# A change to a kernel

A Trainium2 kernel in raw Bass. Each change is traced through the code before it is run; then its result is given, and at the end why.

## The kernel

This version passes the check below. Parts that the changes do not touch are left out, as marked.

~~~python
import concourse.bass as bass
from concourse import mybir
from contextlib import ExitStack
P = 128
UNROLL = 4
PEEL = 12
LN_EPS = 1e-5
DEG_EPS = 1e-6
def pipeline(eng, count, lag, step, peel=PEEL, until=None, later=None):
    whole = count // UNROLL
    for n in range(peel):
        step(n, n % UNROLL)
    for first, end, do in ((peel, whole * UNROLL, step),) if until is None else ((peel, until, step), (until, whole * UNROLL, later)):
        with eng.Fori(first // UNROLL, end // UNROLL) as g:
            for u in range(UNROLL):
                do(g * UNROLL + u, u)
    for n in range(whole * UNROLL, count + lag):
        do(n, n % UNROLL)
def for_more(eng, first, end, step):
    with eng.Fori(first // UNROLL, end // UNROLL) as g:
        for u in range(UNROLL):
            step(g * UNROLL + u, u)
def live(n, lag, count):
    return not isinstance(n, int) or 0 <= n - lag < count
def reused(eng, done, m, depth, per=1):
    if not isinstance(m, int) or m >= depth:
        eng.wait_ge(done, (m - depth + 1) * per)
def build(nc, x, adj, W_rel, b_rel, W_root, g_gamma, g_beta, Wr, br, W1, b1, W2, b2, f_gamma, f_beta,
          W_t, b_t, W_h, theta, router_w, w1, w2, w3, out):
    F32 = mybir.dt.float32
    ACT = mybir.ActivationFunctionType
    ALU = mybir.AluOpType
    AX = mybir.AxisListType
    B, S, D = x.shape
    T = S // P
    NT = B * T
    E, _, F = W1.shape
    FC = F // P
    K = 2
    H = w1.shape[1]
    HC = -(-H // P)
    HL = H - (HC - 1) * P
    BLOCKS = 2
    NTB = NT // BLOCKS
    NGB = NTB * K + E
    NG = BLOCKS * NGB
    ROW = D + 4
    NOWHERE = 1.0e6
    CAPACITY = float(-(-B * S * 5 // (4 * E)))
    ctx = ExitStack()
    with ctx:
        def sb(name, shape, dt=F32):
            return ctx.enter_context(nc.sbuf_tensor(name, shape, dt))
        def pb(name, shape):
            return ctx.enter_context(nc.psum_tensor(name, shape, F32))
        def sem(name):
            return ctx.enter_context(nc.semaphore(name))
        def dram(name, shape, dt=F32):
            return nc.dram_tensor(name, shape, dt, kind="Internal").ap()
        adjT_dram = dram("adjT_dram", (B, P, T * S))
        X = sb("X", [P, NT, D])
        X0T = sb("X0T", [D, B * S])
        tok_sum = sb("tok_sum", [D, B])
        deg = sb("deg", [P, NT])
        bias1 = sb("bias1", [P, NT])
        rstd1 = sb("rstd1", [P, NT])
        ident = sb("ident", [P, P])
        hold = sb("hold", [1, 1])
        half = sb("half", [P, NT])
        NROW = 2 + 16 + 8
        rows = sb("rows", [NROW, D])
        cols = sb("cols", [D, NROW])
        Wg = sb("Wg", [D, 2, D])
        brel = sb("brel", [P, D])
        ones = sb("ones", [P, P])
        one_S = sb("one_S", [P, P])
        Wr_sb = sb("Wr_sb", [D, E])
        br_b = sb("br_b", [P, E])
        b2_sb = sb("b2_sb", [E, D])
        fgam = sb("fgam", [P, D])
        fbet = sb("fbet", [P, D])
        rank_e = sb("rank_e", [P, E])
        wk = sb("wk", [P, B, K])
        eidx = sb("eidx", [P, B, K], mybir.dt.int32)
        b1s = sb("b1s", [P, B, K, FC])
        b2b = sb("b2b", [P, B, D])
        rv = [sb(f"rv{i}", [P, B]) for i in range(8)]
        r8 = [sb(f"r8_{i}", [P, E]) for i in range(3)]
        oh = sb("oh", [P, B, K, E])
        wd8 = sb("wd8", [E, B])
        b2w = sb("b2w", [B, D])
        b2w_dram = dram("b2w_dram", (B, D))
        Wc = sb("Wc", [D, 3, D])
        bt_row = sb("bt_row", [1, D])
        norm = sb("norm", [P, NT])
        w1T = sb("w1T", [D, E, H])
        w3T = sb("w3T", [D, E, H])
        w2T = sb("w2T", [P, E, HC, D])
        bias3 = sb("bias3", [P, NT])
        rstd3 = sb("rstd3", [P, NT])
        tri = sb("tri", [P, P])
        etab = sb("etab", [P, NG])
        etab_i = sb("etab_i", [1, NG + 8, 2], mybir.dt.int32)
        gidx = sb("gidx", [P, NGB])
        tok_id = sb("tok_id", [P, NT])
        pad_row = sb("pad_row", [P, ROW])
        slots_dram = dram("slots_dram", (NG * P, ROW))
        y_dram = dram("y_dram", (K * NT * P, D))
        dispatch_i = sb("dispatch_i", [P, 4, K], mybir.dt.int32)
        scatter_i = sb("scatter_i", [P, 4], mybir.dt.int32)
        isk1 = sb("isk1", [P, 4, 1])
        gate = sb("gate", [P, NG])
        dest = sb("dest", [P, NG])
        padd = sb("padd", [P, 2])
        W1b = sb("W1b", [P, 4, K, F])
        W2b = sb("W2b", [P, 4, K, FC, D])
        gT = sb("gT", [P, 2, K, FC, S])
        xb = sb("xb", [P, 4, T, D])
        yb = sb("yb", [P, 4, T, D])
        xbeta = sb("xbeta", [P, 4, T, D])
        AJ = sb("AJ", [P, 4, T, S])
        AT = sb("AT", [P, 4, T, S])
        mv = sb("mv", [P, 4, T, 2])
        st = sb("st", [P, 2, T, 6])
        nm = sb("nm", [P, 4, T])
        nb = sb("nb", [P, 4, T])
        ab = sb("ab", [P, 4, 2, T])
        nm1 = sb("nm1", [P, 2, T])
        q = sb("q", [P, 4, 2, T])
        x0 = sb("x0", [P, 2, T, D])
        z = sb("z", [P, 2, T, D])
        xx = sb("xx", [P, 4, T, D])
        hT = sb("hT", [D, 4, S])
        hrel = sb("hrel", [P, 2, T, D + 1])
        cv = sb("cv", [P, 2, T, D])
        mv1 = sb("mv1", [P, 2, T, 2])
        st1 = sb("st1", [P, 2, T, 6])
        q1 = sb("q1", [P, 2, T])
        xp = sb("xp", [P, 2, T, D])
        PS = pb("PS", [P, 8, 512])
        ps = [PS[:, i] for i in range(8)]
        ps_at, ps_cv, ps_z, ps_hr, ps_xp = ps[0:2], ps[2:4], ps[4:6], ps[6], ps[7]
        gflat = gT[:].rearrange("p a k c s -> p (a k c s)")
        wflat = W1b[:].rearrange("p a k f -> p (a k f)")
        W13 = 2 * HC * P
        big = [gflat, wflat, W2b[:].rearrange("p a k c d -> p (a k c d)")]
        small = [t[:].rearrange("p a t c -> p (a t c)") for t in (xb, yb, xbeta)]
        per_big, per_small = 8 * S // W13, 4 * T * D // H
        w13_raw = [big[e // per_big][:, e % per_big * W13:(e % per_big + 1) * W13] for e in range(min(E, 3 * per_big))]
        w13_raw += [b2b[:].rearrange("p b c -> p (b c)")[:, i * W13:(i + 1) * W13] for i in range(E - len(w13_raw))]
        w2_raw = [small[e // per_small][:, e % per_small * H:(e % per_small + 1) * H] for e in range(E)]
        turned = hT[:].rearrange("p (a b) s -> p a (b s)", a=2)
        het = gflat[:, 0:1024].rearrange("p (a t c) -> p a t c", a=4, t=T)
        th = gflat[:, 1024:2048].rearrange("p (a t c) -> p a t c", a=4, t=T)
        dd = wflat[:, 0:512].rearrange("p (a t c) -> p a t c", a=2, t=T)
        oo = wflat[:, 512:1024].rearrange("p (a t c) -> p a t c", a=2, t=T)
        mn = wflat[:, 1024:1536].rearrange("p (a t c) -> p a t c", a=2, t=T)
        ee = wflat[:, 1536:2048].rearrange("p (a t c) -> p a t c", a=2, t=T)
        ajflat = AJ[:].rearrange("p a t s -> p (a t s)")
        rt = [ajflat[:, i * B * E:(i + 1) * B * E].rearrange("p (b e) -> p b e", e=E) for i in range(7)]
        b2flat = b2b[:].rearrange("p b c -> p (b c)")
        lgt = b2flat[:, 0:NT * E].rearrange("p (t e) -> p t e", e=E)
        SR = NT * E
        R_all = [b2flat[:, SR * (i + 1):SR * (i + 2)].rearrange("p (t e) -> p t e", e=E) for i in range(7)]
        x0flat = X0T[:]
        at = [0]
        def carve(*shape):
            n = 1
            for d in shape:
                n *= d
            v = x0flat[:, at[0]:at[0] + n]
            at[0] += n
            if len(shape) == 1:
                return v
            names = "abcd"[:len(shape)]
            return v.rearrange(f"p ({' '.join(names)}) -> p {' '.join(names)}", **dict(zip(names, shape)))
        XR = carve(4, ROW)
        XS = carve(4, ROW)
        xsT = carve(2, P)
        sg = carve(2, H)
        hh = carve(2, HC * P)
        hhT = carve(2, HC, P)
        YS = carve(4, D)
        pay = carve(NT, 4)
        slot = carve(NT, K)
        v_all = [carve(NT) for _ in range(8)]
        etmp = carve(NGB, E)
        cnt = [carve(E) for _ in range(6)]
        cnt_i = carve(E).bitcast(mybir.dt.int32)
        ya = AJ[:].rearrange("p a t s -> p a (t s)")
        ybb = AT[:].rearrange("p a t s -> p a (t s)")
        z_y1, z_y2, z_sum = ya[:, 0, 0:2 * D], ybb[:, 0, 0:2 * D], ya[:, 1, 0:2 * D]
        def tokens(t, m):
            return t[:, bass.ds(m * T, T), :]
        def tile(t, m):
            return t[:, bass.ds(m, 1), :].rearrange("p o c -> p (o c)")
        s_id = sem("s_id"); s_ones = sem("s_ones"); s_row = sem("s_row"); s_wg = sem("s_wg"); s_colp = sem("s_colp"); s_col = sem("s_col")
        x_in = [sem(f"x_in{i}") for i in range(4)]
        adj_in = [sem(f"adj_in{i}") for i in range(4)]
        at_ps = sem("at_ps"); at_sb = sem("at_sb"); at_out = [sem(f"at_out{i}") for i in range(4)]
        stat = sem("stat"); pow0 = sem("pow0"); q_rdy = sem("q_rdy")
        ab_a = sem("ab_a"); nb1 = sem("nb1"); f_nb = sem("f_nb"); c_nb = sem("c_nb"); c_nb3 = sem("c_nb3"); z_rdy = sem("z_rdy"); xx_rdy = sem("xx_rdy")
        z_ps = sem("z_ps"); hT_rdy = sem("hT_rdy"); hr_ps = sem("hr_ps"); hr_rdy = sem("hr_rdy")
        cv_ps = sem("cv_ps"); cv_bias = sem("cv_bias"); cv_read = sem("cv_read"); x1_rdy = sem("x1_rdy"); stat1 = sem("stat1"); q1_rdy = sem("q1_rdy"); pow1 = sem("pow1")
        xp_rdy = sem("xp_rdy"); xp_ps = sem("xp_ps"); xp_sb = sem("xp_sb")
        s_cst = sem("s_cst"); rlink = sem("rlink"); r_g = sem("r_g"); r_lg = sem("r_lg"); r_sub = sem("r_sub"); r_exp = sem("r_exp")
        r_wd8 = sem("r_wd8"); r_b2 = sem("r_b2"); r_b2w = sem("r_b2w"); r_b2d = sem("r_b2d"); r_b2b = sem("r_b2b"); r_done = sem("r_done"); r_eidx = sem("r_eidx")
        w_in = [sem(f"w_in{i}") for i in range(4)]
        f_h = sem("f_h"); f_g = sem("f_g"); f_y = sem("f_y"); f_xn = sem("f_xn"); f_xb = sem("f_xb"); f_xbeta = sem("f_xbeta")
        f_sum = sem("f_sum"); f_st = sem("f_st"); f_q = sem("f_q"); f_pow = sem("f_pow"); f_n = sem("f_n"); f_gm = sem("f_gm"); x2_rdy = sem("x2_rdy")
        s_wc = sem("s_wc"); c_deg = sem("c_deg"); c_norm = sem("c_norm")
        ws_in = sem("ws_in")
        wp_ps = sem("wp_ps"); wp_sb = sem("wp_sb")
        at_in = [sem(f"at_in{i}") for i in range(4)]
        c_st = sem("c_st"); c_q = sem("c_q"); c_pow = sem("c_pow"); c_z = sem("c_z"); c_zt = sem("c_zt"); c_xT = sem("c_xT"); c_p = sem("c_p")
        c_f1 = sem("c_f1"); c_pr = sem("c_pr"); c_hom = sem("c_hom"); c_o = sem("c_o"); c_mn = sem("c_mn"); c_exp = sem("c_exp")
        c_t2 = sem("c_t2"); x3_rdy = sem("x3_rdy"); c_st3 = sem("c_st3"); c_q3 = sem("c_q3"); c_pow3 = sem("c_pow3"); c_z3 = sem("c_z3");
        c_lgp = sem("c_lgp"); c_lg = sem("c_lg")
        qlink = sem("qlink"); q_sub = sem("q_sub"); q_exp = sem("q_exp"); q_M = sem("q_M"); q_rank = sem("q_rank"); q_read = sem("q_read"); q_done = sem("q_done")
        pad_out = sem("pad_out"); p_held = sem("p_held"); d_pad = sem("d_pad")
        d_row = sem("d_row"); d_sc = [sem(f"d_sc{i}") for i in range(4)]
        e_in = [sem(f"e_in{i}") for i in range(4)]
        e_xt = sem("e_xt"); e_xT = sem("e_xT"); e_is = sem("e_is"); e_gate = sem("e_gate"); e_dest = sem("e_dest"); e_h = sem("e_h"); e_silu = sem("e_silu"); e_hh = sem("e_hh")
        e_ht = sem("e_ht"); e_hT = sem("e_hT"); e_y = sem("e_y"); e_ys = sem("e_ys"); e_sc = [sem(f"e_sc{i}") for i in range(4)]
        o_in = [sem(f"o_in{i}") for i in range(4)]; o_b = sem("o_b"); o_out = [sem(f"o_out{i}") for i in range(4)]
        z_in = sem("z_in"); z_b = sem("z_b"); z_out = sem("z_out")
        block = ctx.enter_context(nc.Block())
        L_Z, L_ZT, L_HT, L_XX, L_AT, L_HREL, L_CONV, L_X1, L_XP, L_XPT = 1, 2, 3, 3, 4, 4, 5, 6, 7, 8
        LAG1 = L_XPT
        L_ADJ = 3
        L_STORE = L_ADJ + L_AT + 1
        L_Y, L_SUM, L_N, L_X2 = 1, 2, 4, 5
# ... lines 233 to 235 left out
        ROUTE = B // BLOCKS + 12
        assert ROUTE >= B // BLOCKS + M_LGC and ROUTE % UNROLL == 0
        GIVEN = NG - 2 * NTB
        N_XT, N_H, N_MUL, N_HT, N_Y, N_SC = 1, 2, 3, 4, 5, 6
        def tiles_beside(n):
            j = 2 * (n - ROUTE)
            return range(j, j + 2 if n < B + LAG4 - 1 else NTB)
# ... lines 243 to 248 left out
            def load_raw(e):
                for i, w in enumerate((w1, w3)):
                    raw = w13_raw[e][:, i * HC * P:(i + 1) * HC * P].rearrange("p (c d) -> p c d", c=HC)
                    sp.dma_start(raw[:, 0:HC - 1], w[e, 0:(HC - 1) * P].rearrange("(c p) d -> p c d", p=P)).then_inc(ws_in, 16)
                    sp.dma_start(raw[0:HL, HC - 1], w[e, (HC - 1) * P:H]).then_inc(ws_in, 16)
                sp.dma_start(w2_raw[e], w2[e]).then_inc(ws_in, 16)
# ... lines 255 to 287 left out
            def load_experts(n, u):
                if live(n, 0, B):
                    reused(sp, f_y, n, 4)
                    for k in range(K):
                        e = sp.value_load(eidx[0:1, bass.ds(n, 1), k:k + 1].rearrange("p b k -> p (b k)"), min_val=0, max_val=E - 1)
                        sp.dma_start(W1b[:, u, k], W1[bass.ds(e, 1)].rearrange("o d f -> d (o f)")).then_inc(w_in[u], 16)
                        sp.dma_start(W2b[:, u, k], W2[bass.ds(e, 1)].rearrange("o (c p) d -> p (o c) d", p=P)).then_inc(w_in[u], 16)
# ... lines 295 to 297 left out
            def load_adjT(n, u):
                reused(sp, c_hom, n, 4)
                sp.dma_start(AT[:, u].rearrange("p t i -> p (t i)"), adjT_dram[bass.ds(n, 1)].rearrange("o p f -> p (o f)")).then_inc(at_in[u], 16)
# ... lines 301 to 303 left out
            def load_slots(n, u):
                reused(sp, e_gate, n, 4, per=2)
                reused(sp, e_xt, n, 4)
                sp.dma_start(XS[:, u], slots_dram[bass.ds(n * P, P)]).then_inc(e_in[u], 16)
# ... lines 308 to 313 left out
            def load_slots_and_y(n, u):
                if u == 0:
                    if not isinstance(n, int) or n > GIVEN:
                        sp.wait_ge(z_b, (n - GIVEN) // 2)
                    for i, ybuf in enumerate((z_y1, z_y2)):
                        rows_of = bass.ds(n * (2 * P // 4) + (i * NT * P - GIVEN * (2 * P // 4)), 2 * P)
                        sp.dma_start(ybuf.rearrange("p (t c) -> p t c", c=D), y_dram[rows_of].rearrange("(t p) c -> p t c", p=P)).then_inc(z_in, 16)
                load_slots(n, u)
# ... lines 322 to 327 left out
            def load_y(n, u):
                if live(n, 0, NTB // 4):
                    if not isinstance(n, int) or n >= 4:
                        sp.wait_ge(o_out[u], (n - u) * 4)
                    sp.dma_start(ya[:, u].rearrange("p (t c) -> p t c", c=D), y_dram[bass.ds(n * 4 * P + NTB * P, 4 * P)].rearrange("(t p) c -> p t c", p=P)).then_inc(o_in[u], 16)
                    sp.dma_start(ybb[:, u].rearrange("p (t c) -> p t c", c=D), y_dram[bass.ds(n * 4 * P + (NTB + NT) * P, 4 * P)].rearrange("(t p) c -> p t c", p=P)).then_inc(o_in[u], 16)
            pipeline(sp, NTB // 4, 0, load_y, peel=4)
        @block.gpsimd
        def _(gp):
            gp.memset(ident[:], 0.0).then_inc(s_ones, 1)
            gp.memset(half[:], -0.5).then_inc(s_ones, 1)
            gp.memset(hrel[:, :, :, D:D + 1], 1.0).then_inc(s_ones, 1)
            gp.memset(ones[:], 1.0).then_inc(s_ones, 1)
            gp.memset(one_S[:], 1.0 / S).then_inc(s_ones, 1)
            gp.iota(rank_e[:], pattern=[[-1, E]], base=E, channel_multiplier=0, allow_small_or_imprecise_dtypes=True).then_inc(s_ones, 1)
            gp.wait_ge(s_ones, 6)
            gp.memset(pad_row[:], 0.0).then_inc(pad_out, 1)
# ... lines 345 to 347 left out
            gp.memset(padd[:], 0.0).then_inc(pad_out, 1)
            gp.iota(gidx[:], pattern=[[1, NGB]], base=0, channel_multiplier=0, allow_small_or_imprecise_dtypes=True).then_inc(pad_out, 1)
            gp.iota(tok_id[:], pattern=[[P, NT]], base=0, channel_multiplier=1, allow_small_or_imprecise_dtypes=True).then_inc(pad_out, 1)
            gp.affine_select(out=tri[:], in_=ones[:], compare_op=ALU.is_gt, fill=0.0, base=0,
                             pattern=[[1, P]], channel_multiplier=-1).then_inc(pad_out, 1)
            gp.affine_select(out=ident[:], in_=ident[:], compare_op=ALU.not_equal, fill=1.0, base=0,
                             pattern=[[-1, P]], channel_multiplier=1).then_inc(s_id, 1)
            def step(n, u):
                if live(n, 0, B):
# ... lines 357 to 359 left out
                    gp.wait_ge(pow0, n + 1)
                    gp.tensor_tensor(ab[:, u, 0], q[:, u, 0], ones[:, 0:T], ALU.add)
                    gp.tensor_tensor(ab[:, u, 1], q[:, u, 0], nm[:, u], ALU.mult).then_inc(ab_a, 1)
                m = n - L_X1
# ... lines 364 to 392 left out
            def held(done, value, before):
                if not isinstance(before, int) or before > 0:
                    gp.wait_ge(p_held, before)
                gp.wait_ge(done, value)
                gp.tensor_tensor(padd[:, 0:1], padd[:, 1:2], padd[:, 1:2], ALU.add).then_inc(p_held, 1)
            def dispatch(j, v, before=None):
                if before is None:
                    gp.wait_ge(d_row, j + 1)
                else:
                    held(d_row, j + 1, before)
                for k in range(K):
                    gp.indirect_dma_start(slots_dram, bass.IndirectOffsetOnAxis(ap=dispatch_i[:, v, k:k + 1].bitcast(mybir.dt.uint32), axis=0),
                                          XR[:, v], None).then_inc(d_sc[v], 16)
            def gnn1(n, u):
# ... lines 407 to 424 left out
            def give(n, u, before):
                m = n - N_SC
                if live(n, N_SC, NG):
                    v = (u - N_SC) % 4
                    gp.wait_ge(e_dest, m + 1)
                    held(e_ys, m + 1, before)
                    gp.indirect_dma_start(y_dram, bass.IndirectOffsetOnAxis(ap=scatter_i[:, v:v + 1].bitcast(mybir.dt.uint32), axis=0),
                                          YS[:, v], None, bounds_check=K * NT * P - 1, oob_is_err=False).then_inc(e_sc[v], 16)
            def give_and_dispatch(n, u):
                given = max(n - N_SC, 0) if isinstance(n, int) else n - N_SC
                sent = (n + 1) // 2 if isinstance(n, int) else (n - u) // 2 + (u + 1) // 2
                give(n, u, given + sent)
                if u % 2 == 0:
                    if isinstance(n, int):
                        dispatch(NTB + n // 2, u // 2, max(n - N_SC + 1, 0) + sent)
                    else:
                        dispatch((n - u) // 2 + (NTB + u // 2), u // 2, given + sent + 1)
            pipeline(gp, NG, N_SC, give_and_dispatch, until=2 * NTB, later=lambda n, u: give(n, u, n - N_SC + NTB))
        @block.scalar
        def _(act):
            act.wait_ge(s_colp, 1)
            act.activation(cols[:], ps_z[0][:, 0:NROW], ACT.Copy).then_inc(s_col, 1)
            act.wait_ge(s_col, 1)
            def step(n, u):
                m = n - L_XPT
                if live(n, L_XPT, B):
                    act.wait_ge(xp_ps, m + 1)
                    act.activation(X0T[:, bass.ds(m * S, S)], ps_xp[:, 0:S], ACT.Identity, accum_out=tok_sum[:, bass.ds(m, 1)]).then_inc(xp_sb, 1)
                m = n - L_XP
                if live(n, L_XP, B):
                    v = (u - L_XP) % 4
                    act.wait_ge(nb1, m + 1)
                    reused(act, xp_ps, m, 2)
                    for t in range(T):
                        last = act.activation(xp[:, v % 2, t], tile(X, m * T + t), ACT.Identity, scale=rstd1[:, bass.ds(m * T + t, 1)], bias=bias1[:, bass.ds(m * T + t, 1)])
                    last.then_inc(xp_rdy, 1)
                m = n - L_HT
                if live(n, L_HT, B):
                    v = (u - L_HT) % 4
                    act.wait_ge(z_ps, m + 1)
                    reused(act, cv_ps, m, 4)
                    act.activation(hT[:, v], ps_z[v % 2][:, 0:S], ACT.Identity, scale=cols[:, 0:1], bias=cols[:, 1:2]).then_inc(hT_rdy, 1)
                m = n - L_XX
                if live(n, L_XX, B):
                    v = (u - L_XX) % 4
                    act.wait_ge(ab_a, m + 1)
                    reused(act, x1_rdy, m, 4)
                    for t in range(T):
                        last = act.activation(xx[:, v, t], tile(X, m * T + t), ACT.Identity, scale=ab[:, v, 0, t:t + 1], bias=ab[:, v, 1, t:t + 1])
                    last.then_inc(xx_rdy, 1)
                m = n - L_AT
                if live(n, L_AT, B):
                    v = (u - L_AT) % 4
                    act.wait_ge(at_ps, m + 1)
                    reused(act, cv_ps, m, 4)
                    if not isinstance(m, int) or m >= 4:
                        act.wait_ge(at_out[v], (m - v) * 4)
                    act.activation(AT[:, v], ps_at[v % 2][:].rearrange("p (t i) -> p t i", t=T), ACT.Copy).then_inc(at_sb, 1)
                m = n - L_HREL
                if live(n, L_HREL, B):
                    v = (u - L_HREL) % 4
                    act.wait_ge(hr_ps, m + 1)
                    reused(act, cv_ps, m, 2)
                    act.activation(hrel[:, v % 2, :, 0:D], ps_hr[:, 0:S].rearrange("p (t c) -> p t c", t=T), ACT.Copy).then_inc(hr_rdy, 1)
            pipeline(act, B, LAG1, step)
            act.wait_ge(pad_out, 4)
            act.dma_start(slots_dram.rearrange("(g p) c -> p g c", p=P), pad_row[:].unsqueeze(1).to_broadcast([P, NG, ROW])).then_inc(d_pad, 16)
            act.wait_ge(r_sub, 1)
            act.activation(rt[2], rt[1], ACT.Exp).then_inc(r_exp, 1)
            act.wait_ge(r_sub, 2)
            act.activation(rt[2], rt[1], ACT.Exp).then_inc(r_exp, 1)
            for e in range(E):
                act.wait_ge(wp_ps, e + 1)
                p1, p3, p2 = ps[2 + e % 2 * 3:5 + e % 2 * 3]
                act.activation(w1T[:, e], p1[:, 0:H], ACT.Copy)
                act.activation(w3T[:, e], p3[:, 0:H], ACT.Copy)
                act.activation(w2T[:, e, 0:HC - 1], p2[:, 0:(HC - 1) * D].rearrange("p (c d) -> p c d", d=D), ACT.Copy)
                act.activation(w2T[0:HL, e, HC - 1], p2[0:HL, (HC - 1) * D:HC * D], ACT.Copy).then_inc(wp_sb, 1)
            act.wait_ge(r_sub, 3)
            act.activation(rv[5][:], rv[4][:], ACT.Exp).then_inc(r_exp, 1)
            act.wait_ge(r_b2, 1)
            act.activation(b2w[:], ps[1][0:B, 0:D], ACT.Copy).then_inc(r_b2w, 1)
            act.wait_ge(r_done, 1)
            def ffn0(n, u):
                m = n - L_N
                if live(n, L_N, B):
                    v = (u - L_N) % 4
                    act.wait_ge(f_nb, m + 1)
                    for t in range(T):
                        last = act.activation(yb[:, v, t], yb[:, v, t], ACT.Identity, scale=q[:, v, 0, t:t + 1], bias=nb[:, v, t:t + 1])
                    last.then_inc(f_n, 1)
                if live(n, 0, B):
                    reused(act, f_sum, n, 4, per=2)
                    for t in range(T):
                        last = act.activation(xb[:, u, t], tile(X, n * T + t), ACT.Identity, scale=rstd1[:, bass.ds(n * T + t, 1)], bias=bias1[:, bass.ds(n * T + t, 1)])
                    last.then_inc(f_xn, 1)
                    reused(act, f_y, n, 2)
                    for k in range(K):
                        act.wait_ge(f_h, n * K + k + 1)
                        for c in range(FC):
                            act.activation(gT[:, u % 2, k, c], ps[(u % 2) * K + k][:, c * S:(c + 1) * S], ACT.Gelu,
                                           bias=b1s[:, bass.ds(n, 1), k, c:c + 1].rearrange("p b c -> p (b c)")).then_inc(f_g, 1)
            pipeline(act, B, LAG3, ffn0)
            act.wait_ge(f_y, B)
            act.wait_ge(c_norm, 1)
            def rows_out(j, v, turns):
                if not isinstance(turns, int) or turns > 0:
                    act.wait_ge(d_sc[v], turns * (16 * K))
                one = bass.ds(j, 1)
                act.activation(XR[:, v, 0:D], tile(X, j), ACT.Identity, scale=rstd3[:, one], bias=bias3[:, one])
                act.activation(XR[:, v, D:ROW], pay[:, one].rearrange("p o c -> p (o c)"), ACT.Copy)
                act.activation(dispatch_i[:, v], slot[:, one].rearrange("p o k -> p (o k)"), ACT.Copy).then_inc(d_row, 1)
            def route_exp(b):
                of_block = slice(b * NTB, (b + 1) * NTB)
                act.wait_ge(q_sub, b + 1)
                act.activation(R_all[1][:, of_block], R_all[0][:, of_block], ACT.Exp).then_inc(q_exp, 1)
            def gnn1(n, u):
                m = n - M_X3
                if live(n, M_X3, B):
                    act.wait_ge(c_mn, m + 1)
                    reused(act, x3_rdy, m, 2)
                    act.activation(ee[:, (u - M_X3) % 2], mn[:, (u - M_X3) % 2], ACT.Exp).then_inc(c_exp, 1)
                m = n - M_PR
                if live(n, M_PR, B):
                    v = (u - M_PR) % 4
                    pp = PS[:, 2 + 2 * (v % 2):4 + 2 * (v % 2)]
                    act.wait_ge(c_p, m + 1)
                    reused(act, c_hom, m, 2)
                    reused(act, c_o, m, 4, per=3)
                    for t in range(T):
                        last = act.activation(hrel[:, v % 2, t, 0:D], pp[:, t, 0:D], ACT.Copy, scale=norm[:, bass.ds(m * T + t, 1)])
                    last.then_inc(c_f1, 1)
                    act.activation(het[:, v], pp[:, :, D:2 * D], ACT.Copy)
                    act.activation(th[:, v], pp[:, :, 2 * D:3 * D], ACT.Tanh, scale=0.5).then_inc(c_pr, 1)
                m = n - M_Z3
                if live(n, M_Z3, B):
# ... lines 561 to 564 left out
                    for t in range(T):
                        last = act.activation(x0[:, v % 2, t], tile(X, m * T + t), ACT.Identity, scale=rstd3[:, bass.ds(m * T + t, 1)], bias=bias3[:, bass.ds(m * T + t, 1)])
                    last.then_inc(c_z3, 1)
                m = n - M_Z
                if live(n, M_Z, B):
# ... lines 570 to 572 left out
                    for t in range(T):
                        last = act.activation(z[:, v % 2, t], tile(X, m * T + t), ACT.Identity, scale=q[:, v, 0, t:t + 1], bias=nb[:, v, t:t + 1])
                    last.then_inc(c_z, 1)
                first, second = live(n, M_ZT, B), live(n, M_Z3T, B)
                if first or second:
# ... lines 578 to 582 left out
                    part = slice(0 if first else S, 2 * S if second else S)
                    act.activation(turned[:, u % 2, part], ps[0][:, part], ACT.Copy).then_inc(c_xT, 1)
            pipeline(act, ROUTE, 0, gnn1, peel=16)
            route_exp(0)
# ... lines 587 to 594 left out
            def ffn1(n, u):
                m = n - N_MUL
                if live(n, N_MUL, NG):
                    v = (u - N_MUL) % 4
                    act.wait_ge(e_h, m + 1)
                    reused(act, e_hh, m, 2)
                    act.activation(sg[:, v % 2], ps[1 + v % 2][:, 0:H], ACT.Silu).then_inc(e_silu, 1)
                m = n - N_Y
                if live(n, N_Y, NG):
# ... lines 604 to 606 left out
                    if not isinstance(m, int) or m >= 4:
                        act.wait_ge(e_sc[v], (m - v) * 4)
                    act.activation(YS[:, v], ps[6 + v % 2][:, 0:D], ACT.Copy, scale=gate[:, bass.ds(m, 1)]).then_inc(e_ys, 1)
                m = n - N_HT
                if live(n, N_HT, NG):
                    v = (u - N_HT) % 4
                    act.wait_ge(e_ht, m + 1)
                    reused(act, e_y, m, 2)
                    act.activation(hhT[:, v % 2].rearrange("p c s -> p (c s)"), ps[5][:, 0:HC * P], ACT.Copy).then_inc(e_hT, 1)
            def ffn1_and_rows(n, u):
                ffn1(n, u)
                if u % 2 == 0:
                    rows_out(NTB + n // 2 if isinstance(n, int) else (n - u) // 2 + (NTB + u // 2), u // 2,
                             NTB // 4 + (n // 4 if isinstance(n, int) else (n - u) // 4))
            pipeline(act, GIVEN, 0, ffn1_and_rows, until=2 * NTB, later=ffn1)
            def ffn1_and_store(n, u):
                if u == 3:
                    act.wait_ge(z_b, (n - 3 - GIVEN) // 2 + 2)
                    act.dma_start(out[bass.ds((n - 3 - GIVEN) // 4, 1)].rearrange("b (t p) c -> p (b t) c", p=P), z_sum.rearrange("p (t c) -> p t c", c=D)).then_inc(z_out, 16)
                ffn1(n, u)
# ... lines 627 to 629 left out
            def store(n, u):
                act.wait_ge(o_b, n * 2 + 2)
                act.dma_start(out[bass.ds(n * 2 + B // BLOCKS, 2)].rearrange("b (t p) c -> p (b t) c", p=P), ya[:, u].rearrange("p (t c) -> p t c", c=D)).then_inc(o_out[u], 16)
# ... lines 633 to 637 left out
        def _(dve):
            def held(done, value):
                dve.wait_ge(done, value)
                dve.memset(hold[:], 0.0)
            dve.wait_ge(s_ones, 6)
            dve.wait_ge(s_wg, 48)
            def var_of(v):
                return v[:, :, 1:2].rearrange("p t o -> p (t o)")
            def mean_of(v):
                return v[:, :, 0:1].rearrange("p t o -> p (t o)")
# ... lines 648 to 699 left out
            def link(ins):
                links[0] += 1
                ins.then_inc(rlink, 1)
                dve.wait_ge(rlink, links[0])
            def over_e(v):
                return v.unsqueeze(2).to_broadcast([P, B, E])
            def over_b(v):
                return v.unsqueeze(1).to_broadcast([P, B, E])
# ... lines 708 to 713 left out
            def softmax(src, dst, nth):
                link(dve.tensor_reduce(rv[0][:], src, AX.X, ALU.max))
                dve.tensor_tensor(rt[1], src, over_e(rv[0][:]), ALU.subtract).then_inc(r_sub, 1)
                dve.wait_ge(r_exp, nth)
                link(dve.tensor_reduce(rv[0][:], rt[2], AX.X, ALU.add))
                link(dve.reciprocal(rv[1][:], rv[0][:]))
                link(dve.tensor_tensor(dst, rt[2], over_e(rv[1][:]), ALU.mult))
# ... lines 721 to 727 left out
            def first_max(w, top, key, hot):
                link(dve.tensor_reduce(top, w, AX.X, ALU.max))
                link(dve.tensor_tensor(key, w, over_e(top), ALU.is_equal))
                link(dve.tensor_tensor(key, key, over_b(rank_e[:]), ALU.mult))
                link(dve.tensor_reduce(rv[7][:], key, AX.X, ALU.max))
                link(dve.tensor_tensor(hot, key, over_e(rv[7][:]), ALU.is_equal))
# ... lines 734 to 791 left out
            def qlink_(ins):
                qlinks[0] += 1
                ins.then_inc(qlink, 1)
                dve.wait_ge(qlink, qlinks[0])
            def oe(v, n=NTB):
                return v.unsqueeze(2).to_broadcast([P, n, E])
            def ot(v, n=NTB):
                return v.unsqueeze(1).to_broadcast([P, n, E])
            def route(b):
                def blk(t):
                    return t[:, b * NTB:(b + 1) * NTB]
                R = [blk(r) for r in R_all]
# ... lines 804 to 833 left out
                for e in range(E):
                    dve.tensor_tensor_scan(col(R[6], e), ones[:, 0:NTB], col(R[5], e), 0.0, ALU.mult, ALU.add).then_inc(q_read, 1)
                dve.wait_ge(q_read, (b + 1) * E)
                qlink_(dve.tensor_tensor(R[5], R[6], R[5], ALU.subtract))
# ... lines 838 to 842 left out
                qlink_(dve.tensor_copy(cnt[1], cnt_i))
                qlink_(dve.tensor_tensor_scan(cnt[2], ones[:, 0:E], cnt[1], 0.0, ALU.mult, ALU.add))
                qlink_(dve.tensor_tensor(cnt[3], cnt[2], cnt[1], ALU.subtract))
                qlink_(dve.tensor_scalar(cnt[4], cnt[3], float(P), float(b * NGB * P), ALU.mult, ALU.add))
# ... lines 847 to 860 left out
            def col(t, c):
                return t[:, :, c:c + 1].rearrange("p t c -> p (t c)")
# ... lines 863 to 883 left out
                if old:
                    dve.wait_ge(c_exp, k + 1)
                    dve.wait_ge(c_t2, k + 1)
                    dve.scalar_tensor_tensor(tokens(X, k), ee[:, w % 2], -1.0, tokens(X, k), ALU.add, ALU.add).then_inc(x3_rdy, 1)
                if mid:
                    dve.wait_ge(c_o, m * 3 + 1)
                    dve.scalar_tensor_tensor(dd[:, v % 2], th[:, v], 1.0, dd[:, v % 2], ALU.add, ALU.mult).then_inc(c_o, 1)
                if new:
                    reused(dve, c_z, n, 4)
                    dve.wait_ge(c_st, (n + 1) * 2 * T)
                    dve.tensor_scalar(nm[:, u], mean_of(mv[:, u]), -1.0, None, ALU.mult).then_inc(c_q, 1)
                    dve.tensor_scalar(q[:, u, 0], var_of(mv[:, u]), LN_EPS, None, ALU.add).then_inc(c_q, 1)
                if mid:
                    dve.wait_ge(c_o, m * 3 + 2)
                    dve.scalar_tensor_tensor(oo[:, v % 2], dd[:, v % 2], 0.5, het[:, v], ALU.mult, ALU.add).then_inc(c_o, 1)
                if old:
                    held(x3_rdy, k + 1)
                    for t in range(T):
                        dve.bn_stats(st1[:, w % 2, t], tile(X, k * T + t)).then_inc(c_st3, 1)
                if mid:
                    dve.wait_ge(c_o, m * 3 + 3)
                    reused(dve, c_exp, m, 2)
                    dve.tensor_scalar(mn[:, v % 2], oo[:, v % 2], 0.0, None, ALU.min).then_inc(c_mn, 1)
                if old:
                    held(c_st3, k * 2 * T + T)
                    for t in range(T):
                        dve.bn_aggr(mv1[:, w % 2, t], st1[:, w % 2, t]).then_inc(c_st3, 1)
                if mid:
                    dve.scalar_tensor_tensor(tokens(X, m), oo[:, v % 2], 0.0, tokens(X, m), ALU.max, ALU.add).then_inc(c_t2, 1)
                if old:
                    reused(dve, c_nb3, k, 2)
                    dve.wait_ge(c_st3, (k + 1) * 2 * T)
                    dve.tensor_scalar(nm1[:, w % 2], mean_of(mv1[:, w % 2]), -1.0, None, ALU.mult).then_inc(c_q3, 1)
                    dve.tensor_scalar(q1[:, w % 2], var_of(mv1[:, w % 2]), LN_EPS, None, ALU.add).then_inc(c_q3, 1)
            pipeline(dve, ROUTE, 0, gnn1, peel=16)
            dve.wait_ge(pad_out, 7)
            qlink_(dve.memset(hh[:, :, H:HC * P], 0.0))
            route(0)
            for n in range(ROUTE, B + LAG4):
                gnn1(n, n % UNROLL)
            route(1)
            def ffn1(n, u):
                m = n - N_MUL
                if live(n, N_MUL, NG):
                    v = (u - N_MUL) % 4
                    dve.wait_ge(e_silu, m + 1)
                    reused(dve, e_ht, m, 2)
                    dve.tensor_tensor(hh[:, v % 2, 0:H], ps[3 + v % 2][:, 0:H], sg[:, v % 2], ALU.mult).then_inc(e_hh, 1)
                m = n - N_XT
                if live(n, N_XT, NG):
                    v = (u - N_XT) % 4
                    dve.wait_ge(e_xt, m + 1)
                    reused(dve, e_h, m, 2)
                    dve.tensor_copy(xsT[:, v % 2], ps[0][:, 0:P]).then_inc(e_xT, 1)
                    dve.tensor_scalar(isk1[:, v], XS[:, v, D + 2:D + 3], etab[:, bass.ds(m, 1)], None, ALU.is_equal).then_inc(e_is, 1)
                m = n - N_XT
                if live(n, N_XT, NG):
                    v = (u - N_XT) % 4
                    dve.wait_ge(e_is, m + 1)
                    dve.scalar_tensor_tensor(gate[:, bass.ds(m, 1)], isk1[:, v], XS[:, v, D + 1:D + 2], XS[:, v, D:D + 1], ALU.mult, ALU.add).then_inc(e_gate, 1)
                    dve.scalar_tensor_tensor(dest[:, bass.ds(m, 1)], isk1[:, v], -float(NT * P), XS[:, v, D + 3:D + 4], ALU.mult, ALU.add).then_inc(e_gate, 1)
                m = n - N_Y
                if live(n, N_Y, NG):
                    v = (u - N_Y) % 4
                    if not isinstance(m, int) or m >= 4:
                        dve.wait_ge(e_sc[v], (m - v) * 4)
                    dve.wait_ge(e_gate, (m + 1) * 2)
                    dve.tensor_scalar(scatter_i[:, v:v + 1], dest[:, bass.ds(m, 1)], 1.0, None, ALU.mult).then_inc(e_dest, 1)
            pipeline(dve, GIVEN, 0, ffn1)
            def ffn1_and_sum(n, u):
                ffn1(n, u)
                if u == 1:
                    j = (n - 1 - GIVEN) // 4
                    dve.wait_ge(z_in, j * 32 + 32)
                    if not isinstance(n, int) or n > GIVEN + 1:
                        dve.wait_ge(z_out, j * 16)
                    dve.tensor_tensor(z_sum, z_y1, z_y2, ALU.add).then_inc(z_b, 1)
                if u == 2:
                    j = (n - 2 - GIVEN) // 4
                    dve.wait_ge(z_b, j * 2 + 1)
                    dve.tensor_tensor(z_sum, z_sum, X[:, bass.ds(j * 2, 2), :].rearrange("p t c -> p (t c)"), ALU.add).then_inc(z_b, 1)
            for u in range(UNROLL):
                ffn1_and_sum(GIVEN + u, u)
            for_more(dve, GIVEN + 4, NG, ffn1_and_sum)
            for n in range(NG, NG + N_SC):
                ffn1(n, n % UNROLL)
            def last_sum(n, u):
                dve.wait_ge(o_in[u], (n - u) * 8 + 32)
                dve.tensor_tensor(ybb[:, u], ybb[:, u], ya[:, u], ALU.add).then_inc(o_b, 1)
                dve.wait_ge(o_b, n * 2 + 1)
                dve.tensor_tensor(ya[:, u], ybb[:, u], X[:, bass.ds(n * 4 + NTB, 4), :].rearrange("p t c -> p (t c)"), ALU.add).then_inc(o_b, 1)
            pipeline(dve, NTB // 4, 0, last_sum, peel=4)
        @block.tensor
        def _(pe):
            pe.wait_ge(s_id, 1)
            pe.wait_ge(s_row, 64)
            pe.transpose(ps_z[0][:, 0:NROW], rows[:], ident[0:NROW, 0:NROW]).then_inc(s_colp, 1)
            pe.wait_ge(s_col, 1)
            pe.wait_ge(s_wg, 48)
            def step(n, u):
                m = n - L_XPT
                if live(n, L_XPT, B):
                    v = (u - L_XPT) % 4
                    pe.wait_ge(xp_rdy, m + 1)
                    reused(pe, xp_sb, m, 1)
                    for t in range(T):
                        last = pe.transpose(ps_xp[:, t * P:(t + 1) * P], xp[:, v % 2, t], ident[:])
# ... lines 991 to 1009 left out
                if live(n, L_HREL, B):
# ... lines 1011 to 1013 left out
                    for t in range(T):
                        last = pe.matmul(ps_hr[:, t * D:(t + 1) * D], hT[:, v, t * P:(t + 1) * P], Wg[:, 0], start=True, stop=True)
                    last.then_inc(hr_ps, 1)
                m = n - L_CONV
                if live(n, L_CONV, B):
# ... lines 1019 to 1022 left out
                    for t in range(T):
                        acc = ps_cv[v % 2][:, t * S:t * S + D + 1]
                        for j in range(T):
                            pe.matmul(acc, AT[:, v, j, t * P:(t + 1) * P], hrel[:, v % 2, j], start=(j == 0), stop=False)
                        last = pe.matmul(ps_cv[v % 2][:, t * S:t * S + D], hT[:, v, t * P:(t + 1) * P], Wg[:, 1], start=False, stop=True)
                    last.then_inc(cv_ps, 1)
            pipeline(pe, B, LAG1, step)
            pe.wait_ge(r_g, 1)
            pe.matmul(ps[0][:, 0:B * E], one_S[:], rt[0].rearrange("p b e -> p (b e)"), start=True, stop=True).then_inc(r_lg, 1)
            pe.wait_ge(cv_read, B)
            pe.wait_ge(ws_in, 16 * 5 * E)
            for e in range(E):
                p1, p3, p2 = ps[2 + e % 2 * 3:5 + e % 2 * 3]
                if e >= 2:
                    pe.wait_ge(wp_sb, e - 1)
                for i, pi in enumerate((p1, p3)):
                    for c in range(HC):
                        h = P if c < HC - 1 else HL
# ... lines 1041 to 1045 left out
            pe.wait_ge(r_wd8, 1)
            pe.matmul(ps[1][0:B, 0:D], wd8[:], b2_sb[:], start=True, stop=True).then_inc(r_b2, 1)
            pe.wait_ge(r_b2w, 1)
            pe.wait_ge(cv_read, B)
            def ffn0(n, u):
                if live(n, 0, B):
                    pe.wait_ge(w_in[u], (n - u) * 16 + 64)
                    reused(pe, f_g, n, 2, per=K * FC)
                    for k in range(K):
                        for c in range(FC):
                            last = pe.matmul(ps[(u % 2) * K + k][:, c * S:(c + 1) * S], W1b[:, u, k, c * P:(c + 1) * P], X0T[:, bass.ds(n * S, S)], start=True, stop=True)
                        last.then_inc(f_h, 1)
                m = n - L_Y
# ... lines 1059 to 1071 left out
            def ranks(b):
                chosen = R_all[4][:, b * NTB:(b + 1) * NTB].rearrange("p t e -> p (t e)")
                pe.wait_ge(q_M, b + 1)
                if b > 0:
                    pe.wait_ge(q_done, b)
                pe.matmul(ps[1][:, 0:NTB * E], tri[:], chosen, start=True, stop=True)
                pe.matmul(ps[1][:, NTB * E:2 * NTB * E], ones[:], chosen, start=True, stop=True).then_inc(q_rank, 1)
            def gnn1(n, u):
                first, second = live(n, M_ZT, B), live(n, M_Z3T, B)
# ... lines 1081 to 1103 left out
                if live(n, M_LG, B):
# ... lines 1105 to 1107 left out
                    for t in range(T):
                        last = pe.matmul(ps[7][:, t * E:(t + 1) * E], turned[:, (u - 1) % 2, S + t * P:S + (t + 1) * P], cols[:, 18:26], start=True, stop=True)
                    last.then_inc(c_lgp, 1)
                m = n - M_P
                if live(n, M_P, B):
                    v = (u - M_P) % 4
                    pp = PS[:, 2 + 2 * (v % 2):4 + 2 * (v % 2)]
                    pe.wait_ge(c_xT, m + 1)
                    reused(pe, c_pr, m, 2)
                    for t in range(T):
                        pe.matmul(pp[:, t, 0:3 * D], turned[:, (u - 1) % 2, t * P:(t + 1) * P], Wc[:].rearrange("p a c -> p (a c)"), start=True, stop=False)
                        last = pe.matmul(pp[:, t, 2 * D:3 * D], ones[0:1, :], bt_row[:], start=False, stop=True)
                    last.then_inc(c_p, 1)
            pipeline(pe, ROUTE, 0, gnn1, peel=16)
            ranks(0)
            for n in range(ROUTE, B + LAG4):
                gnn1(n, n % UNROLL)
            ranks(1)
            pe.wait_ge(q_done, BLOCKS)
            pe.wait_ge(wp_sb, E)
            pe.wait_ge(wp_sb, E)
            def ffn1(n, u):
                _, (e_of_h, e_of_y) = nc.values_load_multi_w_load_instructions(
                    etab_i[0:1, bass.ds(n, 1), :].rearrange("p s a -> p (s a)"), engines=(mybir.EngineType.PE,), min_val=0, max_val=E - 1)
                m = n - N_Y
                if live(n, N_Y, NG):
                    v = (u - N_Y) % 4
                    pe.wait_ge(e_hT, m + 1)
                    reused(pe, e_ys, m, 2)
                    for c in range(HC):
                        h = P if c < HC - 1 else HL
                        last = pe.matmul(ps[6 + v % 2][:, 0:D], hhT[0:h, v % 2, c], w2T[0:h, bass.ds(e_of_y, 1), c].rearrange("p o d -> p (o d)"), start=(c == 0), stop=(c == HC - 1))
                    last.then_inc(e_y, 1)
                m = n - N_XT
                if live(n, N_XT, NG):
                    v = (u - N_XT) % 4
                    pe.wait_ge(e_in[v], (m - v) * 4 + 16)
                    reused(pe, e_xT, m, 1)
                    pe.transpose(ps[0][:, 0:P], XS[:, v, 0:D], ident[:]).then_inc(e_xt, 1)
                m = n - N_HT
                if live(n, N_HT, NG):
                    v = (u - N_HT) % 4
                    pe.wait_ge(e_hh, m + 1)
                    reused(pe, e_hT, m, 1)
                    for c in range(HC):
                        last = pe.transpose(ps[5][:, c * P:(c + 1) * P], hh[:, v % 2, c * P:(c + 1) * P], ident[:])
                    last.then_inc(e_ht, 1)
                m = n - N_H
                if live(n, N_H, NG):
                    v = (u - N_H) % 4
                    pe.wait_ge(e_xT, m + 1)
                    reused(pe, e_silu, m, 2)
                    reused(pe, e_hh, m, 2)
                    pe.matmul(ps[1 + v % 2][:, 0:H], xsT[:, v % 2], w1T[:, bass.ds(e_of_h, 1)].rearrange("p o h -> p (o h)"), start=True, stop=True)
                    pe.matmul(ps[3 + v % 2][:, 0:H], xsT[:, v % 2], w3T[:, bass.ds(e_of_h, 1)].rearrange("p o h -> p (o h)"), start=True, stop=True).then_inc(e_h, 1)
            pipeline(pe, NG, N_SC, ffn1)
_INS = ['x', 'adj', 'L0_gnn_W_rel', 'L0_gnn_b_rel', 'L0_gnn_W_root', 'L0_gnn_ln_gamma', 'L0_gnn_ln_beta', 'L0_ffn_Wr',
        'L0_ffn_br', 'L0_ffn_W1', 'L0_ffn_b1', 'L0_ffn_W2', 'L0_ffn_b2', 'L0_ffn_gamma', 'L0_ffn_beta', 'L1_gnn_W_t',
        'L1_gnn_b_t', 'L1_gnn_W_h', 'L1_gnn_theta', 'L1_ffn_router_w', 'L1_ffn_w1', 'L1_ffn_w2', 'L1_ffn_w3']
def kernel(**inputs):
    import numpy as _np
    import concourse.bacc as _bacc
    from concourse import mybir as _mybir
    from concourse.bass_utils import run_bass_kernel_spmd as _run
    nc = _bacc.Bacc("TRN2", target_bir_lowering=False, num_devices=1)
    arrays, args = {}, []
    for name in _INS:
        a = _np.ascontiguousarray(inputs[name])
        arrays[f"in_{name}"] = a
        args.append(nc.dram_tensor(f"in_{name}", a.shape, _mybir.dt.from_np(a.dtype), kind="ExternalInput").ap())
    args.append(nc.dram_tensor("out", inputs['x'].shape, _mybir.dt.float32, kind="ExternalOutput").ap())
    build(nc, *args)
    r = _run(nc, [arrays], core_ids=[0])
    return r.results[0]["out"]
~~~

## The check

Each version is built for the chip and then run in the instruction-level simulator with its race detector on. The run must end, and the outputs must be finite and agree with the reference within bounds. A version can fail by a data race, a semaphore race, a deadlock, NaN or inf, wrong values, a read of memory that it has not written, or a refusal by the build. The simulator fills memory that was never written with NaN and refuses most reads of bytes that still belong to an earlier tile.

## Change 1, to the kernel above

~~~diff
--- before.py
+++ after.py
@@ -28,6 +28,7 @@
 def build(nc, x, adj, W_rel, b_rel, W_root, g_gamma, g_beta, Wr, br, W1, b1, W2, b2, f_gamma, f_beta,
           W_t, b_t, W_h, theta, router_w, w1, w2, w3, out):
     F32 = mybir.dt.float32
+    R32 = mybir.dt.float32r
     ACT = mybir.ActivationFunctionType
     ALU = mybir.AluOpType
     AX = mybir.AxisListType
@@ -93,8 +94,8 @@
         Wc = sb("Wc", [D, 3, D])
         bt_row = sb("bt_row", [1, D])
         norm = sb("norm", [P, NT])
-        w1T = sb("w1T", [D, E, H])
-        w3T = sb("w3T", [D, E, H])
+        w1T = sb("w1T", [D, E, H+1])
+        w3T = sb("w3T", [D, E, H+1])
         w2T = sb("w2T", [P, E, HC, D])
         bias3 = sb("bias3", [P, NT])
         rstd3 = sb("rstd3", [P, NT])
@@ -176,7 +177,7 @@
             return v.rearrange(f"p ({' '.join(names)}) -> p {' '.join(names)}", **dict(zip(names, shape)))
         XR = carve(4, ROW)
         XS = carve(4, ROW)
-        xsT = carve(2, P)
+        xsT = sb("xsT", [P, 2, P])
         sg = carve(2, H)
         hh = carve(2, HC * P)
         hhT = carve(2, HC, P)
@@ -496,8 +497,8 @@
             for e in range(E):
                 act.wait_ge(wp_ps, e + 1)
                 p1, p3, p2 = ps[2 + e % 2 * 3:5 + e % 2 * 3]
-                act.activation(w1T[:, e], p1[:, 0:H], ACT.Copy)
-                act.activation(w3T[:, e], p3[:, 0:H], ACT.Copy)
+                act.activation(w1T[:, e].bitcast(R32), p1[:, 0:H+1], ACT.Copy)
+                act.activation(w3T[:, e].bitcast(R32), p3[:, 0:H+1], ACT.Copy)
                 act.activation(w2T[:, e, 0:HC - 1], p2[:, 0:(HC - 1) * D].rearrange("p (c d) -> p c d", d=D), ACT.Copy)
                 act.activation(w2T[0:HL, e, HC - 1], p2[0:HL, (HC - 1) * D:HC * D], ACT.Copy).then_inc(wp_sb, 1)
             act.wait_ge(r_sub, 3)
@@ -934,7 +935,7 @@
                     v = (u - N_XT) % 4
                     dve.wait_ge(e_xt, m + 1)
                     reused(dve, e_h, m, 2)
-                    dve.tensor_copy(xsT[:, v % 2], ps[0][:, 0:P]).then_inc(e_xT, 1)
+                    dve.tensor_copy(xsT[:, v % 2].bitcast(R32), ps[0][:, 0:P]).then_inc(e_xT, 1)
                     dve.tensor_scalar(isk1[:, v], XS[:, v, D + 2:D + 3], etab[:, bass.ds(m, 1)], None, ALU.is_equal).then_inc(e_is, 1)
                 m = n - N_XT
                 if live(n, N_XT, NG):
@@ -1158,8 +1159,8 @@
                     pe.wait_ge(e_xT, m + 1)
                     reused(pe, e_silu, m, 2)
                     reused(pe, e_hh, m, 2)
-                    pe.matmul(ps[1 + v % 2][:, 0:H], xsT[:, v % 2], w1T[:, bass.ds(e_of_h, 1)].rearrange("p o h -> p (o h)"), start=True, stop=True)
-                    pe.matmul(ps[3 + v % 2][:, 0:H], xsT[:, v % 2], w3T[:, bass.ds(e_of_h, 1)].rearrange("p o h -> p (o h)"), start=True, stop=True).then_inc(e_h, 1)
+                    pe.matmul(ps[1 + v % 2][:, 0:H+1], xsT[:, v % 2].bitcast(R32), w1T[:, bass.ds(e_of_h, 1)].rearrange("p o h -> p (o h)").bitcast(R32), start=True, stop=True)
+                    pe.matmul(ps[3 + v % 2][:, 0:H+1], xsT[:, v % 2].bitcast(R32), w3T[:, bass.ds(e_of_h, 1)].rearrange("p o h -> p (o h)").bitcast(R32), start=True, stop=True).then_inc(e_h, 1)
             pipeline(pe, NG, N_SC, ffn1)
 _INS = ['x', 'adj', 'L0_gnn_W_rel', 'L0_gnn_b_rel', 'L0_gnn_W_root', 'L0_gnn_ln_gamma', 'L0_gnn_ln_beta', 'L0_ffn_Wr',
         'L0_ffn_br', 'L0_ffn_W1', 'L0_ffn_b1', 'L0_ffn_W2', 'L0_ffn_b2', 'L0_ffn_gamma', 'L0_ffn_beta', 'L1_gnn_W_t',
~~~

### Trace

1. The hunks, in order.
 - `R32` names float32r.
 - `w1T` and `w3T` grow from `[D, E, H]` to `[D, E, H+1]`.
 - `xsT` leaves the `X0T` carve and becomes its own tensor `[P, 2, P]`. The carves after it (`sg`, `hh`, `hhT`, `YS`, ...) move down by 256 columns.
 - Scalar engine: the two copies out of `p1` and `p3` write `w1T[:, e]` and `w3T[:, e]` as R32 and read `0:H+1`.
 - Vector engine: the `xsT` copy writes R32.
 - Tensor engine: the two expert matmuls take R32 operands and write `0:H+1` of banks 1 to 4.
 - No semaphore, wait or increment changes.

2. Sizes. `AT` in PSUM is T*S wide in one 512-column bank and S = T*128, so T=2 and S=256. The carves on `X0T` are used with P partitions, so D=128. `gflat`'s 8*S columns equal 4*K*FC*S/2, so FC=2. For H, `p2` holds HC*D columns in one bank, so HC is at most 4. The raw weight slices fit the buffers with HC=3, and the padding to H+1 suggests an odd H such as 341, with HL=85. The exact H is not printed; 341 is used below. E=8 and B=32 fit `rt`, `R_all` and `ranks`.

3. Space. In floats per partition:
 - `X` and `X0T`: 16384.
 - `b2b`: 4096.
 - The three expert weight tables: 8528.
 - `W1b`, `W2b`, `gT`: 6144.
 - `xb`, `yb`, `xbeta`: 3072.
 - `AJ` and `AT`: 4096.
 - `x0`, `z`, `xx`, `hT`, `hrel`, `cv`, `xp`: 4612.
 - The small tensors: about 4809.

 The old total is about 51741 floats, or 206964 bytes. The change adds 2*8*4 = 64 bytes and 2*128*4 = 1024 bytes, giving 208052. The Trainium skill's SBUF page puts about 208 KiB as usable. About 4800 bytes remain, which should absorb alignment of the small tensors.

4. Does moving `xsT` break an alias or an order? Its writer is `dve.tensor_copy(xsT[:, v % 2]...)`, after `reused(dve, e_h, m, 2)`. Its reader waits `pe.wait_ge(e_xT, m + 1)`. For m=0 the write has no earlier reader. For m=2 it waits e_h≥1, the completion of the m=0 pair of matmuls. For the last m, NG-1, the wait is e_h≥NG-2. The new tensor aliases nothing. The shifted carves stay within the same `X0T`, whose users before this stage are unchanged, and they shrink the carved total. This is closed.

5. Are the types consistent? Both operands of both matmuls are R32, and each has a producer that writes R32: the scalar copies for `w1T` and `w3T`, the vector copy for `xsT`. `w2T` remains F32 with `hhT` F32. The moving width becomes 342, even, if H is 341. The output is 342 fp32 columns, 1368 bytes, inside a 2048-byte bank. The `w1T` row is now H+1 long, and `rearrange("p o h -> p (o h)")` over one expert gives exactly H+1 columns, matching the output. Rounding of float32r is small beside a usual tolerance, although the bound is not printed.

6. Do the wider matmuls collide in PSUM? Banks 1 and 2 are read by Silu, and banks 3 and 4 by the vector multiply. Reuse of a bank waits on `e_silu` and `e_hh` for m-2. The banks are the same as before, and collision goes by bank and quadrant, not by column. The extra output column is read by nobody: the readers take `0:H`. This is closed.

7. Who writes column H of `p1` and `p3` before the scalar engine reads `p1[:, 0:H+1]`? The tensor loop goes over c in range(HC) with `h = P if c < HC - 1 else HL`, so the transposes yield (HC-1)*P + HL = H columns: 0 to 340. The transpose calls themselves, in lines 1041 to 1045, are left out, but `h` is computed to size them, and `load_raw` fills only `raw[0:HL, HC - 1]`. Column 341 therefore has no writer in this stage.

8. Can an older write supply column 341? Take e=0: `ps[2:5]`, so p1 is bank 2 and p3 is bank 3. These were `ps_cv`, written at `t * S:t * S + D + 1`, which for t=1 is columns 256 to 384. Column 341 holds a finite stale convolution value there. The read is of written memory, and the scalar engine's wait on `wp_ps` follows the tensor engine's `pe.wait_ge(cv_read, B)`. For e=0 the question closes.

9. Take e=1: `ps[5:8]`, so p1 is bank 5 and p3 is bank 6. Bank 5 is `ps_z[1]`, read as `ps_z[v % 2][:, 0:S]`, columns 0 to 255. Bank 6 is `ps_hr`, written at `t * D:(t + 1) * D` for t=0,1, again 0 to 255. Weight transposes add columns up to 340. Nothing printed before this point writes column 341 of bank 5 or bank 6. Router work uses `ps[0]`, adjacency transposes `ps[0:2]`, and `ffn0` comes later. The step lines 991 to 1009 are left out, but the printed consumers of `ps_z` need only 256 columns.

10. So at e=1, `act.activation(w1T[:, e].bitcast(R32), p1[:, 0:H+1], ACT.Copy)` reads 128 partitions of one never-written column. The later odd experts, 3, 5 and 7, repeat it. On a chip it would be harmless garbage feeding only the unread output column. The simulator fills it with NaN and the check names such a read as a fault. If only NaN were tracked, the same bytes would surface as NaN.

11. Forecast. Space, ordering, types and bank use close. The finding is the read of column H of banks 5 and 6 at e=1, met on every schedule and before the expert stage. It ranks as an uninitialised read, with NaN on the way as its second face. The doubt left is the omitted transpose lines and the inferred H.

Verdict before the run: it reads memory that it has not written, or goes out of bounds (chance of passing: 22 in 100).

### Result

The version read memory that it had not written, or went out of bounds.

~~~text
RuntimeError: Attempt to read data for psum tensor PS (id: 1) accessed memory that's partially uninitialized
~~~

## Trying a fix

Steps 7, 9 and 10 already found it: the message's `PS` is the tensor behind `p1` and `p3`, and the widened reads `p1[:, 0:H+1]` and `p3[:, 0:H+1]` take column `H`. The repair here fills the tables' padding column from written bytes, rounded as R32.

~~~diff
--- before.py
+++ after.py
@@ -498,6 +498,8 @@
                 act.wait_ge(wp_ps, e + 1)
                 p1, p3, p2 = ps[2 + e % 2 * 3:5 + e % 2 * 3]
-                act.activation(w1T[:, e].bitcast(R32), p1[:, 0:H+1], ACT.Copy)
-                act.activation(w3T[:, e].bitcast(R32), p3[:, 0:H+1], ACT.Copy)
+                act.activation(w1T[:, e, 0:H].bitcast(R32), p1[:, 0:H], ACT.Copy)
+                act.activation(w1T[:, e, H:H + 1].bitcast(R32), p1[:, 0:1], ACT.Copy)
+                act.activation(w3T[:, e, 0:H].bitcast(R32), p3[:, 0:H], ACT.Copy)
+                act.activation(w3T[:, e, H:H + 1].bitcast(R32), p3[:, 0:1], ACT.Copy)
                 act.activation(w2T[:, e, 0:HC - 1], p2[:, 0:(HC - 1) * D].rearrange("p (c d) -> p c d", d=D), ACT.Copy)
                 act.activation(w2T[0:HL, e, HC - 1], p2[0:HL, (HC - 1) * D:HC * D], ACT.Copy).then_inc(wp_sb, 1)
~~~

Every PSUM read now stays within the H columns that the transposes likely write, and column `H` of both tables gets a finite R32 copy of column 0. The new copies precede the one that increments `wp_sb`, so its waits still cover them and no count changes. No space is added. The product's padding column is read by nobody. What remains is a second fault hidden behind the first, such as a float32r build rule or rounding outside the unprinted bound. Chance of passing: 82 in 100.

The patched version passed the check.

The run confirms that the build and simulator accept the tables with column `H` filled from column 0; the patched version was not run on a chip. It cures the fault, keeps the whole change, and gives up only two extra scalar copies per expert. "Every PSUM read now stays within the H columns" is false: the unchanged `p2` copies read up to `HC * D`. That the transposes write `H` columns was a guess at left-out lines.

## Why change 1 failed

The check and the message give the rule: a copy out of PSUM like these may read only bytes that some instruction has written, even where the value is never used. Before the change, `p1[:, 0:H]`, `p3[:, 0:H]`, tables `H` wide and matmul outputs of `0:H` kept every one of these accesses off the pad column.

On a chip, by the code, stale column H would reach only column H of the matmul output. Silu and the multiply read `0:H`, so only the checker objects (not run).

The trace in hindsight. The forecast was right. Step 10 decided it, resting on step 9's account of banks 5 and 6. The space sum recounts to 51741 floats, 206964 bytes before the change and 208052 after, leaving about 4800. Step 7 rested on the left-out transpose lines and step 9 partly on the left-out step lines; H=341, E=8 and B=32 were inferred. The failing run shows that some column of `PS` in a read was unwritten. The patched version's pass, with only the two copies changed, places it there, and shows that the `H+1` tables and the float32r operands are accepted by this check.

To carry over. When a PSUM read is widened, for example to pad an odd width for a changed operand type, check that every added column has an earlier writer in each bank that the read can take; old data can hide the gap in one bank and not in the next.
